# A change to a kernel

A Trainium2 kernel in raw Bass for eight cores. Each change is traced through the code before it is run; then its result is given, and at the end why.

## The inputs

From the reference program:

~~~python
kernel_name = 'mk_early_fusion_d1_tok_img4096_r4_9874d1'
~~~

The reference program's inputs, by name, type and shape, before any split over the cores:

~~~text
x: float32 [16, 128, 64, 2]
txt: float32 [16, 128, 1024]
L0_tok_log_dt: float32 [128]
L0_tok_B: float32 [128, 64, 2]
L0_tok_inv_A_real: float32 [128, 64]
L0_tok_A_imag: float32 [128, 64]
L0_attn_Win: float32 [128, 1024]
L0_attn_bin: float32 [128]
L0_attn_ln1_w: float32 [4, 128]
L0_attn_ln1_b: float32 [4, 128]
L0_attn_phz_re: float32 [4, 128]
L0_attn_phz_im: float32 [4, 128]
L0_attn_lc_re: float32 [4, 128]
L0_attn_lc_im: float32 [4, 128]
L0_attn_sc_lin: float32 [4, 128]
L0_attn_ln2_w: float32 [4, 128]
L0_attn_ln2_b: float32 [4, 128]
L0_attn_W1: float32 [4, 512, 128]
L0_attn_b1: float32 [4, 512]
L0_attn_W2: float32 [4, 128, 512]
L0_attn_b2: float32 [4, 128]
L0_attn_lnl_w: float32 [128]
L0_attn_lnl_b: float32 [128]
L0_attn_Wout: float32 [1024, 128]
L0_attn_bout: float32 [1024]
L0_ffn_gate_w: float32 [8, 1024]
L0_ffn_base_w: float32 [1024, 1024]
L0_ffn_base_b: float32 [1024]
L0_ffn_lora_A: float32 [8, 16, 1024]
L0_ffn_lora_B: float32 [8, 1024, 16]
~~~

## The kernel

This version passes the check below. Parts that the changes do not touch are left out, as marked.

~~~python
from contextlib import ExitStack
import numpy as np
import concourse.bass as bass
from concourse import mybir
F32 = mybir.dt.float32
F32R = mybir.dt.float32r
U32 = mybir.dt.uint32
ALU = mybir.AluOpType
ACT = mybir.ActivationFunctionType
AX = mybir.AxisListType
P = 128
CORES = 8
ALL_BATCH = 16
BATCH = ALL_BATCH // CORES
SEQ = 256
TOK = 128
VOC = 1024
KC = VOC // P
STATES = 64
DIM = 128
DFF = 512
FC = DFF // P
DEPTH = 4
EXPERTS = 8
RANK = 16
EPS = 1e-5
TILES = 2 * BATCH
# ... lines 28 to 38 left out
CA = BATCH * KC
POWERS = [P * a + NB * par for par in range(P // NB) for a in range(KC)]
# ... lines 41 to 48 left out
PI_IN = float(np.nextafter(np.float32(np.pi), np.float32(0)))
LN1_W, LN1_B, PHZ_RE, PHZ_IM, LC_RE, LC_IM, SC_LIN, LN2_W, LN2_B, B2, LNL_W, LNL_B = range(12)
N_VEC = 12
ER = EXPERTS * RANK
# ... lines 53 to 61 stand in the diff
WF_PIECE = N_WF // (LOADS * SPLITS)
assert WF_PIECE * LOADS * SPLITS == N_WF and WF_PIECE % 2 == 0
TILE_OF = [2 * b + 1 for b in range(BATCH)] + [2 * b for b in range(BATCH)]
assert BATCH == 2
# ... lines 66 to 71 left out
EARLY, EARLY_LAYERS = 8, 1
def double(eng, step, rot, products, layers, m, end):
    n_layers = layers.stop - layers.start
    while m < end:
        k = min(m, SEQ - 1 - m)
        here = lambda part: rot[:, part, layers, 1:1 + k]
        turn = lambda part: rot[:, part, layers, m:m + 1].to_broadcast([P, n_layers, k])
        part_of = lambda n: products[:, n, 0:n_layers * k].rearrange("p (l k) -> p l k", l=n_layers)
        step(*(eng.tensor_tensor(part_of(n), here(a), turn(b), ALU.mult)
               for n, (a, b) in enumerate(((0, 0), (1, 1), (0, 1), (1, 0)))))
        step(eng.tensor_tensor(rot[:, 0, layers, m + 1:m + 1 + k], part_of(0), part_of(1), ALU.subtract),
             eng.tensor_tensor(rot[:, 1, layers, m + 1:m + 1 + k], part_of(2), part_of(3), ALU.add))
        m *= 2
def double_one(eng, step, rot, products, l, m, end):
    while m < end:
        k = min(m, SEQ - 1 - m)
        here = lambda part: rot[:, part, l, 1:1 + k]
        turn = lambda part: rot[:, part, l, m:m + 1]
        step(*(eng.tensor_scalar(products[:, n, 0:k], here(1), turn(1 - n), None, ALU.mult) for n in range(2)))
        step(*(eng.scalar_tensor_tensor(rot[:, n, l, m + 1:m + 1 + k], here(0), turn(n), products[:, n, 0:k], ALU.mult, op)
               for n, op in enumerate((ALU.subtract, ALU.add))))
        m *= 2
def made(n, ring=RING):
    return n + (1 + ring)
def half(h):
    return slice(h * HALF, (h + 1) * HALF)
def half_made(n, h, ring=RING):
    return made(HALVES * n + h, HALVES * ring)
def free(n):
    return n + 1
def both_free(n):
    return HALVES * free(n)
def build(nc, log_dt, tok_a, tok_c, txt, win_n, bin_, vecs, b1, w1_t, w2_n, experts, row_bias, out):
    with ExitStack() as whole:
        def sb(ctx, name, shape, dt=F32):
            return ctx.enter_context(nc.sbuf_tensor(name, shape, dt))
        def psum(ctx, name, shape, dt=F32):
            return ctx.enter_context(nc.psum_tensor(name, shape, dt))
        def sem(ctx, name):
            return ctx.enter_context(nc.semaphore(name))
        hc = sb(whole, "hc", [P, BATCH, SEQ // P, DIM])
        row = sb(whole, "row", [P, TILES, VOC])
        ident = sb(whole, "ident", [P, P])
        center = sb(whole, "center", [P, P])
        center_sc = sb(whole, "center_sc", [P, DEPTH, P])
        minus_half = sb(whole, "minus_half", [P, 4])
        vec = sb(whole, "vec", [P, DEPTH, N_VEC])
        b1_sb = sb(whole, "b1_sb", [P, DEPTH, FC])
        w1 = sb(whole, "w1", [P, DEPTH, DFF])
        bin_row = sb(whole, "bin_row", [P, DIM])
        rot = sb(whole, "rot", [P, 2, DEPTH, SEQ])
        rotation_products = sb(whole, "rotation_products", [P, 4, P])
        rate = sb(whole, "rate", [P, DEPTH])
        kT = sb(whole, "kT", [P, CA, TOK])
        winc = sb(whole, "winc", [P, KC, DIM])
        state0 = sb(whole, "state0", [P, 2, DEPTH])
        w2_raw = sb(whole, "w2_raw", [P, DEPTH, DFF])
# ... lines 129 to 132 left out
        with ExitStack() as late:
            wf = sb(late, "wf", [P, 2, N_WF], F32R)
            layers_and_experts(nc, sb, psum, sem, experts, row_bias, row, hc, ident, center, center_sc, minus_half, vec, b1_sb,
                               w1, w2_raw, bin_row, rot, rotation_products, rate, state0, kT, winc, mv, wf, out)
def tokens_and_projection(nc, sb, psum, sem, log_dt, tok_a, tok_c, txt, win_n, bin_, vecs, b1, w1_t, w2_n,
                          hc, row, ident, center, center_sc, minus_half, vec, b1_sb, w1, w2_raw, bin_row, rot, rotation_products,
                          rate, state0, kT, winc, mv):
    with ExitStack() as ctx:
# ... lines 141 to 143 left out
        both = sb(ctx, "both", [P, 2, TOK, BATCH])
# ... lines 145 to 148 left out
        half = sb(ctx, "half", [P, DEPTH])
# ... lines 150 to 205 left out
        y2_made = sem(ctx, "y2_made")
# ... lines 207 to 242 left out
        def _(sp):
            sp.dma_start(ldt[:], log_dt.to_broadcast([P, TOK])).then_inc(par_in, 16)
            for part in (RE, IM):
                sp.dma_start(par[part], tok_a).then_inc(par_in, 16)
            sp.dma_start(vec[:], vecs).then_inc(vec_in, 16)
            for k in range(2):
                for part in (RE, IM):
                    sp.dma_start(c_in_sb[part, k], tok_c[k]).then_inc(c_in, 16)
            sp.dma_start(win[:], win_n).then_inc(win_in, 16)
            sp.dma_start(bin_sb[:], bin_).then_inc(win_in, 16)
            for b in range(BATCH):
                sp.dma_start(row[:, 2 * b + 1], txt[b]).then_inc(text_in[b], 16)
            sp.dma_start(b1_sb[:], b1).then_inc(ffn_in, 16)
            sp.dma_start(w1[:], w1_t).then_inc(ffn_in, 16)
            sp.dma_start(w2_raw[:], w2_n).then_inc(ffn_in, 16)
            sp.wait_ge(ffn_in, 48)
        @block.gpsimd
        def _(pool):
            count = [0]
            def step(*several):
                for ins in several:
                    count[0] += 1
                    ins.then_inc(pool_small, 1)
# ... lines 266 to 305 left out
            def expand_y(n):
# ... lines 307 to 310 left out
                pool.tensor_tensor(
                    y[:, n % RING_BLOCKS, 1], w_im[:, hs, NA:].unsqueeze(3).to_broadcast([P, H_BLOCK, NB1, NB0]),
                    n2[:, hs].unsqueeze(2).to_broadcast([P, H_BLOCK, NB1, NB0]), ALU.mult).then_inc(y2_made, 1)
# ... lines 314 to 326 left out
            pool.memset(half[:], 0.5).then_inc(consts, 1)
# ... lines 328 to 362 left out
        def _(dve):
            count = [0]
            def issue(ins):
                count[0] += 1
                ins.then_inc(dve_small, 1)
# ... lines 368 to 379 left out
            X, THETA, K, R, RHO, DT, EAR, T, OMT, EM1, E, S2, ER_, EI, PAR2, AR2, A2, Q, AR, TA = range(20)
# ... lines 381 to 411 left out
            dve.tensor_scalar(whole_turns, turns[:], ROUND, None, ALU.add).then_inc(rounded, 1)
# ... lines 413 to 417 left out
            dve.tensor_scalar(center[:], ident[:], -1.0 / DIM, None, ALU.add).then_inc(center_made, 1)
# ... lines 419 to 463 left out
            def expand(n):
# ... lines 465 to 480 left out
                dve.tensor_tensor(x[:, r], x_ps, x[:, r], ALU.add).then_inc(xs_made, 1)
# ... lines 482 to 492 left out
            def row_eps(at):
                dve.wait_ge(mv_made, at.stop)
                dve.tensor_scalar(var_eps[:, at], mv[:, at, 1], EPS, None, ALU.add).then_inc(ve_made, 1)
            def scale_items(i, of):
                dve.wait_ge(rstd_made, max(1, i - BATCH + 2))
                dve.scalar_tensor_tensor(place(hc, i), of, rstd[:, i:i + 1], bin_row[:], ALU.mult, ALU.add).then_inc(items_made, 1)
# ... lines 499 to 522 left out
        def _(act):
            X, THETA, K, R, RHO, DT, EAR, T, OMT, EM1, E, S2, ER_, EI = range(14)
# ... lines 525 to 530 left out
            act.activation(small[:, T], small[:, X], ACT.Tanh, scale=0.5).then_inc(act_small, 1)
# ... lines 532 to 534 left out
            def round_turns(q):
                act.wait_ge(turns_steps, q * TURN_STEPS + 1)
                act.wait_ge(dve_tables, TABLES * q)
                act.activation(whole_turns, turns[:], ACT.Copy, bias=ROUND).then_inc(rounded, 1)
            def sines(q):
# ... lines 540 to 544 left out
                def cosine(dst, part, at):
                    act.activation(dst, size_of_turn[part, :, at], ACT.Sin, scale=-TURN, bias=half_pi[part]).then_inc(trig_made, 1)
# ... lines 547 to 571 left out
            act.activation(winc[:].rearrange("p c d -> p (c d)"), win[:], ACT.Copy, scale=-1.0 / VOC, accum_out=win_mean[:]).then_inc(win_counted, 1)
            act.wait_ge(win_counted, 1)
            act.activation(win[:], win[:], ACT.Identity, bias=win_mean[:]).then_inc(win_centered, 1)
# ... lines 575 to 610 left out
        def _(pe):
            def expand(n):
# ... lines 613 to 616 left out
                pe.wait_ge(y2_made, n + 1)
# ... lines 618 to 632 left out
            def project(i):
# ... lines 634 to 639 left out
                for c in range(KC):
                    rows = xT[:, i, c] if i < BATCH else kT[:, (i - BATCH) * KC + c]
                    mm = pe.matmul(proj_bank[i], rows, winc[:, c], start=(c == 0), stop=(c == KC - 1))
                mm.then_inc(proj_done, 1)
            def center_weights():
                pe.wait_ge(center_made, 1)
                pe.wait_ge(win_centered, 1)
                for k, bank in enumerate(winc_bank):
                    for c in range(4):
                        at = slice((4 * k + c) * P, (4 * k + c + 1) * P)
                        mm = pe.matmul(bank[:, c], win[:, at], center[:], start=True, stop=True)
                    mm.then_inc(winc_done, 1)
# ... lines 652 to 654 left out
            def turn_text(k):
# ... lines 656 to 659 left out
                for c in range(4):
                    mm = pe.transpose(text_bank[k][:, c], row[:, 2 * b + 1, (4 * part + c) * P:(4 * part + c + 1) * P], ident[:])
# ... lines 662 to 665 left out
            center_weights()
# ... lines 667 to 675 left out
            for k in range(2):
                for c in range(4):
                    mm = pe.transpose(rows_bank[k][:, c], kT[:, 4 * k + c], ident[:])
                mm.then_inc(rows_turned, 1)
            project(BATCH)
def layers_and_experts(nc, sb, psum, sem, experts, row_bias, row, hc, ident, center, center_sc, minus_half, vec, b1_sb,
                       w1, w2_raw, bin_row, rot, rotation_products, rate, state0, kT, winc, mv, wf, out):
    with ExitStack() as ctx:
        def buf(name, shape, dt=F32):
# ... lines 685 to 693 stand in the diff
        xn = [buf(f"xn{n}", [P, CH, P]) for n in (1, 2)]
        w2c = buf("w2c", [P, DEPTH, FC, DIM])
# ... lines 696 to 701 stand in the diff
        y2 = buf("y2l", [P, SEQ])
        s = buf("s", [P, FC, SEQ])
        wf_raw = buf("wf_raw", [P, LOAD_RING - 1, SPLITS, WF_PIECE])
        bias = kT[:].rearrange("p a h -> p (a h)").rearrange("p (k v) -> p k v", k=2)
        late_stats = buf("late_stats", [P, HALVES, 6])
# ... lines 707 to 710 left out
        ag = buf("ag", [P, AG])
        z_hi = buf("z_hi", [P, RING, P], F32R)
        z_lo = buf("z_lo", [P, RING, P], F32R)
        r_stats = buf("r_stats", [P, HALVES, 6])
# ... lines 715 to 720 left out
        x_hi = buf("x_hi", [P, RING, VOC], F32R)
        x_lo = buf("x_lo", [P, RING, VOC], F32R)
# ... lines 723 to 734 left out
        banks = psum(ctx, "banks", [P, 8, 512])
        pair = lambda b: banks[:, b:b + 2].rearrange("p b v -> p (b v)")
        c_ps = [banks[:, b, 0:SEQ].rearrange("p (c d) -> p c d", c=CH) for b in (0, 3)]
        turned_y = banks[:, 1].rearrange("p (k l) -> p k l", k=2)
        gain = banks[:, 2].rearrange("p (k l) -> p k l", k=2)
        y = banks[:, 4, 0:SEQ]
        m_ps = [banks[:, 5 + j % 3, 0:SEQ] for j in range(FC)]
        low_ps = banks[:, 3, 0:P]
        level_ps = banks[:, 2, 0:1]
        ag_ps = banks[:, 0, 0:2 * AG].rearrange("p (k n) -> p k n", k=2)
        y_ps = pair(1)
        x_ps = pair(4)
# ... lines 747 to 756 stand in the diff
        late_rows_turned = sem(ctx, "late_rows_turned")
        late_rows_moved = sem(ctx, "late_rows_moved")
        late_counted = sem(ctx, "late_counted")
        late_aggregated = sem(ctx, "late_aggregated")
        late_ve_made = sem(ctx, "late_ve_made")
        late_rstd_made = sem(ctx, "late_rstd_made")
        late_projected = sem(ctx, "late_projected")
        late_items_made = sem(ctx, "late_items_made")
        weights_done = sem(ctx, "weights_done")
        weights_made = sem(ctx, "weights_made")
# ... lines 767 to 776 left out
        y2_made = sem(ctx, "y2l_made")
        m_done = sem(ctx, "m_done")
        s_made = sem(ctx, "s_made")
        load_in = [sem(ctx, f"load_in{r}") for r in range(LOAD_RING)]
        rot_steps = sem(ctx, "rot_steps")
        rot_dve_steps = sem(ctx, "rot_dve_steps")
        late_rotations = sem(ctx, "late_rotations")
        eps_made = sem(ctx, "eps_made")
        hi_made = sem(ctx, "hi_made")
        lo_made = sem(ctx, "lo_made")
        lo_dve_made = sem(ctx, "lo_dve_made")
        z_made = sem(ctx, "experts_z_made")
# ... lines 789 to 794 stand in the diff
        r_counted = sem(ctx, "experts_r_counted")
        r_aggregated = sem(ctx, "experts_r_aggregated")
        r_ve_made = sem(ctx, "experts_r_ve_made")
        r_rstd_made = sem(ctx, "experts_r_rstd_made")
        bias_counted = sem(ctx, "bias_counted")
        wout_counted = sem(ctx, "wout_counted")
# ... lines 801 to 819 left out
        result_made = sem(ctx, "experts_result_made")
        x_constants = sem(ctx, "experts_constants")
        x_waited = sem(ctx, "experts_waited")
# ... lines 823 to 829 stand in the diff
            return i % 2 == 0
        shared = w2_raw[:].rearrange("p l f -> p (l f)")[:, 0:SPLITS * WF_PIECE].rearrange("p (k w) -> p k w", k=SPLITS)
        def place_of(load):
            r = load % LOAD_RING
            return wf_raw[:, r] if r < LOAD_RING - 1 else shared
        def piece(n):
# ... lines 836 to 841 stand in the diff
        def carry(eng):
            eng.sem_inc(x_waited, 1)
        @block.sync
        def _(sp):
# ... lines 846 to 863 stand in the diff
            for t in range(TILES):
                for h in range(HALVES):
                    sp.wait_ge(result_made, half_made(t, h))
                    sp.dma_start(out[t // 2, (t % 2) * P:(t % 2 + 1) * P, half(h)], row[:, t, half(h)]).then_inc(stored, 16)
            sp.wait_ge(stored, 16 * TILES * HALVES)
        @block.gpsimd
        def _(pool):
# ... lines 871 to 877 left out
            def split_low(n):
                raw, at = piece(n)
                pool.wait_ge(hi_made, n + 1)
                pool.tensor_tensor(wf[:, 1, at], raw, wf[:, 0, at].bitcast(F32), ALU.subtract).then_inc(lo_made, 1)
# ... lines 882 to 887 stand in the diff
                pool.wait_ge(r_ve_made, t + 1)
                pool.tensor_tensor(r_rstd[:, t:t + 1], r_ve[:], minus_half[:, 0:1], ALU.pow).then_inc(r_rstd_made, 1)
            def row_bias(t):
                if t == 0:
                    pool.wait_ge(bias_in[1], 16)
                pool.wait_ge(row_level_made, t + 1)
                pool.tensor_tensor(row[:, t], row[:, t], bias[:, 1], ALU.add).then_inc(h2_b_made, 1)
            def slot(t, p, after):
                if t == 0:
                    biased_row(TILES - 1)
# ... lines 898 to 900 left out
            pool.memset(eps_part[:], (EPS / DIM) ** 0.5).then_inc(eps_made, 1)
            count = [0]
            def step(*several):
                for ins in several:
# ... lines 905 to 913 stand in the diff
                    row_rstd(0, one)
                if two is not None:
                    row_rstd(1, two)
                if not first_leads(i):
                    row_rstd(0, one)
                for n, (layers, have, want) in enumerate(late.get(i, [])):
                    double(pool, step, rot, rotation_products, layers, have, want)
# ... lines 921 to 937 stand in the diff
            biased_row(2)
            row_bias(0)
            slots(pool, slot)
        @block.vector
        def _(dve):
            count = [0]
            def step(*several):
                for ins in several:
                    count[0] += 1
                    ins.then_inc(rot_dve_steps, 1)
                dve.wait_ge(rot_dve_steps, count[0])
# ... lines 949 to 953 left out
            def split_low(n):
                raw, at = piece(n)
                dve.wait_ge(hi_made, n + 1)
                dve.tensor_tensor(wf[:, 1, at], raw, wf[:, 0, at].bitcast(F32), ALU.subtract).then_inc(lo_dve_made, 1)
# ... lines 958 to 961 left out
            def copy_second(u):
                dve.wait_ge(var_made[1], u + 1)
                dve.wait_ge(centered[1], u + 1)
                if u == 0:
                    dve.wait_ge(weights_made, 1)
                dve.tensor_tensor(hc[:, u % BATCH], c_ps[u % BATCH], b2_row[:, u // BATCH].unsqueeze(1).to_broadcast([P, CH, P]),
                                  ALU.add).then_inc(copied[1], 1)
            def late_row_stats():
                for h in range(HALVES):
                    dve.wait_ge(late_rows_turned, h + 1)
                    dve.bn_stats(late_stats[:, h], late_rows_ps[h]).then_inc(late_counted, 1)
            def late_row_moments():
                dve.wait_ge(late_counted, HALVES)
                dve.bn_aggr(late_mv, late_stats[:].rearrange("p a b -> p (a b)")).then_inc(late_aggregated, 1)
                dve.wait_ge(late_aggregated, 1)
                dve.tensor_scalar(late_ve[:], late_mv[:, 1:2], EPS, None, ALU.add).then_inc(late_ve_made, 1)
            def late_tokens():
                dve.wait_ge(late_projected, 1)
                dve.wait_ge(late_rstd_made, 1)
                dve.scalar_tensor_tensor(place(hc, LATE_TOKENS), late_proj_ps, late_rstd[:], bin_row[:], ALU.mult, ALU.add
                                         ).then_inc(late_items_made, 1)
            def gate_pick(t):
# ... lines 984 to 988 left out
                dve.tensor_tensor(ag[:], ag_ps[:, 0], ag[:], ALU.add).then_inc(ag_added, 1)
                dve.wait_ge(ag_added, made(t, 1))
                carry(dve)
                dve.max(top[:], ag[:, ER:AG]).then_inc(gate_steps, 1)
# ... lines 993 to 995 left out
                dve.max_index(top_at[:], top[:], ag[:, ER:AG]).then_inc(gate_steps, 1)
# ... lines 997 to 1001 left out
            def gate_weigh(t):
                g = t * GATE_STEPS
                dve.wait_ge(ratio_made, t + 1)
                dve.tensor_scalar(share[:, 0:1], ratio[:], -1.0, 1.0, ALU.mult, ALU.add).then_inc(gate_steps, 1)
                dve.tensor_scalar(share[:, 1:2], ratio[:], 1.0, None, ALU.add).then_inc(gate_steps, 1)
                dve.wait_ge(gate_steps, g + 7)
                dve.tensor_scalar(weight[:], picked[:, 0], share[:, 0:1], None, ALU.mult).then_inc(gate_steps, 1)
            def low_rank(t):
                g = t * GATE_STEPS
                dve.wait_ge(gate_steps, g + 9)
                dve.scalar_tensor_tensor(weight[:], picked[:, 1], share[:, 1:2], weight[:], ALU.mult, ALU.add).then_inc(weight_made, 1)
# ... lines 1013 to 1016 left out
            def finish(t, p):
                dve.wait_ge(h2_b_made, made(t))
                for h in range(HALVES):
                    dve.wait_ge(r_done, half_made(t, h, 1))
                    dve.scalar_tensor_tensor(row[:, t, half(h)], r_ps[:, half(h)], r_rstd[:, t:t + 1], row[:, t, half(h)],
                                             ALU.mult, ALU.add).then_inc(result_made, 1)
# ... lines 1023 to 1028 left out
            def wout_level():
                dve.wait_ge(wout_counted, 2)
                dve.tensor_tensor(wout_mean, sums[:, 1:2], sums[:, 2:3], ALU.add).then_inc(wout_mean_made, 1)
            def row_level(t):
                dve.wait_ge(level_done, t + 1)
                if t == 0:
                    dve.wait_ge(bias_counted, 1)
# ... lines 1036 to 1041 stand in the diff
                    dve.wait_ge(y_done, half_made(t, h, 1))
                    dve.scalar_tensor_tensor(row[:, t, half(h)], y_ps[:, half(h)], level[:, t:t + 1], row[:, t, half(h)],
                                             ALU.subtract, ALU.add).then_inc(h2_made, 1)
            def row_stats(t):
                for h in range(HALVES):
                    dve.wait_ge(h2_made, half_made(t, h, 1))
                    dve.bn_stats(r_stats[:, h], row[:, t, half(h)]).then_inc(r_counted, 1)
                dve.wait_ge(r_counted, HALVES * (t + 1))
# ... lines 1050 to 1053 left out
                dve.tensor_scalar(r_ve[:], r_mv[:, 1:2], EPS, None, ALU.add).then_inc(r_ve_made, 1)
            def row_low(t, p, hs=range(HALVES)):
                for h in hs:
                    dve.wait_ge(x_hi_made, half_made(t, h))
                    dve.tensor_tensor(x_lo[:, p, half(h)], x_ps[:, half(h)], x_hi[:, p, half(h)].bitcast(F32), ALU.subtract
# ... lines 1059 to 1062 left out
            def slot(t, p, after):
                gate_pick(t)
                gate_weigh(t)
                low_rank(t)
# ... lines 1067 to 1078 left out
            for l in range(EARLY_LAYERS):
                double_one(dve, step, rot, rotated, l, SEQ // 4, SEQ)
            for i in range(UNITS):
                one, two = halves(i)
                if first_leads(i):
                    if one >= BATCH:
                        copy_first(one)
                    normalize(0, one)
                if two is not None:
                    copy_second(two)
                    normalize(1, two)
                if not first_leads(i):
                    if one >= BATCH:
                        copy_first(one)
# ... lines 1093 to 1106 stand in the diff
                for part in range(2):
                    dve.wait_ge(turned_y_made, one + 1)
                    dve.tensor_tensor_scan(gain[:, part], rate[:, l:l + 1].to_broadcast([P, SEQ]), turned_y[:, part],
                                           state0[:, part, l:l + 1], ALU.mult, ALU.add).then_inc(gain_made, 1)
                if i == 0:
                    late_tokens()
                if one > 0:
                    dve.wait_ge(centered[1], one)
# ... lines 1115 to 1122 stand in the diff
            dve.sem_inc(x_lo_made, HALVES * RING)
            dve.sem_inc(result_made, HALVES * RING)
            dve.wait_ge(x_constants, 1)
            normalize(0, UNITS)
            copy_second(UNITS - 1)
            normalize(1, UNITS - 1)
# ... lines 1129 to 1138 left out
            normalize(0, UNITS + 1)
# ... lines 1140 to 1142 left out
        def _(act):
            def variance(k, u):
# ... lines 1145 to 1147 left out
                for c in range(CH):
                    ins = act.activation(squares[k][:, c], c_ps[u % BATCH][:, c], ACT.Square, scale=DIM ** -0.5,
                                         bias=eps_part[:], accum_out=var[k][:, c:c + 1])
                ins.then_inc(var_made[k], 1)
            def split_high(n):
                load, k = divmod(n, SPLITS)
                raw, at = piece(n)
                if k == 0:
                    act.wait_ge(load_in[load % LOAD_RING], 16 * (load // LOAD_RING + 1))
                act.activation(wf[:, 0, at], raw, ACT.Copy).then_inc(hi_made, 1)
            def move_weights(k):
                act.wait_ge(weights_done, k + 1)
                dst = b2_row[:] if k == 0 else w2c[:, k - 1]
                act.activation(dst, weights_ps[k], ACT.Copy).then_inc(weights_made, 1)
            def scaled_second(u):
                l = u // BATCH
                act.wait_ge(turned[1], u + 1)
                if u > 0:
                    act.wait_ge(m_done, FC * u)
                act.activation(y2[:], t_ps(1, u), ACT.Identity, bias=vec[:, l, LN2_B:LN2_B + 1],
                               scale=vec[:, l, LN2_W:LN2_W + 1]).then_inc(y2_made, 1)
            def hidden_silu(u):
                l = u // BATCH
                for j in range(FC):
                    act.wait_ge(m_done, FC * u + j + 1)
                    if u > 0:
                        act.wait_ge(centered[0], BATCH + u)
                    act.activation(s[:, j], m_ps[j], ACT.Silu, bias=b1_sb[:, l, j:j + 1]).then_inc(s_made, 1)
            def ahead_z(t):
                u = UNITS + t // 2
                act.wait_ge(turned[0], u + 1)
                act.wait_ge(centered[1], UNITS)
                if t >= RING:
                    act.wait_ge(z_lo_made, t - RING + 1)
                act.activation(z[:, t % RING], t_ps(0, u)[:, (t % 2) * P:(t % 2 + 1) * P], ACT.Identity, bias=vec[:, 0, LNL_B:LNL_B + 1],
# ... lines 1183 to 1188 left out
            def ahead_x(t, p):
                act.wait_ge(ag_base_done, free(t))
                for h in range(HALVES):
                    act.wait_ge(x_turned, half_made(t, h, 1))
# ... lines 1193 to 1207 stand in the diff
                act.wait_ge(x_turned, both_free(t + 1))
                act.wait_ge(r_counted, HALVES * (t + 1))
                act.activation(row[:, t], row[:, t], ACT.Identity, bias=level[:, t:t + 1]).then_inc(row_level_made, 1)
# ... lines 1211 to 1227 left out
            for i in range(UNITS):
                one, two = halves(i)
                if first_leads(i):
                    variance(0, one)
                if two is not None:
                    variance(1, two)
                if not first_leads(i):
                    variance(0, one)
                if i == 0:
                    for h in range(HALVES):
                        act.wait_ge(late_counted, h + 1)
# ... lines 1239 to 1248 stand in the diff
                act.wait_ge(turned[0], one + 1)
                if one > 0:
                    act.wait_ge(turned_y_made, one)
                act.activation(y, t_ps(0, one), ACT.Silu, bias=vec[:, l, LN1_B:LN1_B + 1],
                               scale=vec[:, l, LN1_W:LN1_W + 1]).then_inc(y_made, 1)
                if two is not None and first_leads(i):
                    scaled_second(two)
                if i == 0:
                    for k in range(3):
# ... lines 1258 to 1269 stand in the diff
            ahead_z(0)
            ahead_z_hi(0)
            scaled_second(UNITS - 1)
# ... lines 1273 to 1279 stand in the diff
            slots(act, slot)
        @block.tensor
        def _(pe):
            def keep_clock(n, bank):
                for _ in range(n):
                    pe.matmul(banks[:, bank, SEQ:SEQ + P], ident[:], ident[:], start=True, stop=True)
# ... lines 1286 to 1289 left out
            def state_before_mix(u):
                pe.wait_ge(xn_made[0], u + 1)
                if u >= BATCH:
                    pe.wait_ge(copied[0], u - BATCH + 1)
                add_state(u % BATCH, False)
            def center_mix(u):
                for part, conv in enumerate((conv_re, conv_im)):
                    pe.wait_ge(conv_made, 2 * u + part + 1)
                    for c in range(CH):
                        mm = pe.matmul(c_ps[u % BATCH][:, c], conv[:, c * P:(c + 1) * P], center_sc[:, u // BATCH], start=False,
                                       stop=(part == 1 and c == CH - 1))
# ... lines 1301 to 1306 stand in the diff
                mm.then_inc(turned[k], 1)
            def center_weights(k):
                if k < 2:
                    pe.wait_ge(late_rows_moved, k + 1)
                else:
                    pe.wait_ge(weights_made, k - 1)
                for c in range(FC):
# ... lines 1314 to 1325 stand in the diff
            def state_before_back(u):
                pe.wait_ge(xn_made[1], u + 1)
                pe.wait_ge(copied[1], u + 1)
                add_state(u % BATCH, False)
            def back(u, js=range(FC)):
                l = u // BATCH
                for j in js:
                    pe.wait_ge(s_made, FC * u + j + 1)
                    for c in range(CH):
                        mm = pe.matmul(c_ps[u % BATCH][:, c], s[:, j, c * P:(c + 1) * P], w2c[:, l, j], start=False,
                                       stop=(j == FC - 1 and c == CH - 1))
                if js[-1] == FC - 1:
                    mm.then_inc(centered[0], 1)
            late_kT = kT[:, KC:2 * KC]
            def late_turn():
                per = KC // HALVES
                for h in range(HALVES):
# ... lines 1343 to 1345 left out
            def late_project():
                for c in range(KC):
                    mm = pe.matmul(late_proj_ps, late_kT[:, c], winc[:, c], start=(c == 0), stop=(c == KC - 1))
                mm.then_inc(late_projected, 1)
            def wide(dst, x_hi_c, x_lo_c, at, start, stop, hs=range(HALVES), x_lo_at=None):
                for k, (x, lo) in enumerate(((x_hi_c, False), (x_hi_c, True), (x_lo_c, False))):
                    if k == 2 and x_lo_at is not None:
                        pe.wait_ge(x_lo_made, x_lo_at)
                    for h in hs:
                        w = wf[:, int(lo), at + h * HALF:at + (h + 1) * HALF]
                        mm = pe.matmul(dst[:, half(h)], x, w, start=(start and k == 0), stop=(stop and k == 2))
# ... lines 1357 to 1364 stand in the diff
                pe.matmul(level_ps, z[:, t % RING], wout_mean, start=True, stop=True).then_inc(level_done, 1)
                pe.wait_ge(z_lo_made, t + 1)
                for h in range(HALVES):
                    if h == HALVES - 1:
                        pe.wait_ge(level_made, t + 1)
                    wide(y_ps, z_hi[:, t % RING], z_lo[:, t % RING], WF_OUT, True, True, [h]).then_inc(y_done, 1)
            def turn_rows(t, hs=range(HALVES)):
                pe.wait_ge(x_lo_made, HALVES * (t + RING))
                for h in hs:
                    pe.wait_ge(h2_made, half_made(t, h, 1))
                    for c in range(h * KC // HALVES, (h + 1) * KC // HALVES):
                        mm = pe.transpose(x_ps[:, c * P:(c + 1) * P], row[:, t, c * P:(c + 1) * P], ident[:])
                    mm.then_inc(x_turned, 1)
            def low_and_gate(t, p):
                pe.wait_ge(ag_added, free(t))
                for c in range(KC):
                    if c % (KC // HALVES) == 0:
                        pe.wait_ge(x_lo_made, half_made(t, c // (KC // HALVES)))
                    cs = slice(c * P, (c + 1) * P)
                    w = wf[:, :, WF_AG + c * AG:WF_AG + (c + 1) * AG]
                    if c == 0:
                        pe.matmul(ag_ps, x_hi[:, p, cs], w, start=True, stop=False)
                    pe.matmul(ag_ps[:, 0], x_lo[:, p, cs], w[:, 0], start=False, stop=False)
                    if c > 0:
# ... lines 1389 to 1394 stand in the diff
                for c in chunks:
                    cs = slice(c * P, (c + 1) * P)
                    mm = wide(r_ps, x_hi[:, p, cs], x_lo[:, p, cs], WF_BASE + c * VOC, c == 0, False, hs,
                              half_made(t, 0) if c == 0 else None)
                    if c == KC - 1 and hs[-1] == HALVES - 1:
# ... lines 1400 to 1406 left out
            def low_output(t, h):
                pe.wait_ge(low_lo_made, made(t, 1))
                wide(r_ps, low_hi[:], low_lo[:], WF_B, False, True, [h]).then_inc(r_done, 1)
            def slot(t, p, after):
# ... lines 1411 to 1413 left out
                if t == 0:
                    low_and_gate(t, p)
                    turn_normal(0, UNITS + 1)
# ... lines 1417 to 1425 left out
                for h in range(HALVES):
                    base(t, p, [7], [h])
                    low_output(t, h)
            for i in range(UNITS):
                one, two = halves(i)
                if i == 0:
# ... lines 1432 to 1457 stand in the diff
                    pe.wait_ge(late_items_made, 1)
                    first_of(1)
                center_mix(one)
                if two is not None and first_leads(i):
                    back(two)
            for n in (ag_done, low_turned):
                pe.sem_inc(n, 1)
            for n in (y_done, x_turned, r_done):
                pe.sem_inc(n, HALVES)
            pe.sem_inc(ag_base_done, RING)
            keep_clock(6, 4)
            turn_normal(0, UNITS)
            turn_normal(1, UNITS - 1)
            state_before_back(UNITS - 1)
            output(0)
            hidden(UNITS - 1)
            turn_rows(0, [0])
            back(UNITS - 1)
# ... lines 1476 to 1478 left out
def kernel(x, txt, L0_tok_log_dt, L0_tok_B, L0_tok_inv_A_real, L0_tok_A_imag, L0_attn_Win, L0_attn_bin,
           L0_attn_ln1_w, L0_attn_ln1_b, L0_attn_phz_re, L0_attn_phz_im, L0_attn_lc_re, L0_attn_lc_im,
           L0_attn_sc_lin, L0_attn_ln2_w, L0_attn_ln2_b, L0_attn_W1, L0_attn_b1, L0_attn_W2, L0_attn_b2,
           L0_attn_lnl_w, L0_attn_lnl_b, L0_attn_Wout, L0_attn_bout, L0_ffn_gate_w, L0_ffn_base_w,
# ... lines 1483 to 1485 left out
    arr = np.asarray
    per_layer = [L0_attn_ln1_w, L0_attn_ln1_b, L0_attn_phz_re, L0_attn_phz_im, L0_attn_lc_re, L0_attn_lc_im,
                 L0_attn_sc_lin, L0_attn_ln2_w, L0_attn_ln2_b, L0_attn_b2]
    once = [np.broadcast_to(arr(v), (DEPTH, DIM)) for v in (L0_attn_lnl_w, L0_attn_lnl_b)]
    def chunked(w):
        w = arr(w)
        return w.reshape(-1, P, w.shape[-1]).transpose(1, 0, 2)
    low_rank = np.concatenate([arr(L0_ffn_lora_A).reshape(EXPERTS * RANK, VOC), arr(L0_ffn_gate_w)], axis=0)
    laid_out = {
        "log_dt": arr(L0_tok_log_dt).reshape(1, TOK),
        "tok_a": np.stack([arr(L0_tok_inv_A_real).T, arr(L0_tok_A_imag).T, arr(L0_tok_B)[..., 0].T,
                           arr(L0_tok_B)[..., 1].T], axis=1),
        "win_n": arr(L0_attn_Win),
        "bin_": arr(L0_attn_bin).reshape(DIM, 1),
        "vecs": np.stack([arr(v) for v in per_layer] + once).transpose(2, 1, 0),
        "b1": arr(L0_attn_b1).reshape(DEPTH, FC, P).transpose(2, 0, 1),
# ... lines 1502 to 1508 stand in the diff
    by_core = []
    for core in range(CORES):
        mine = slice(core * BATCH, (core + 1) * BATCH)
        by_core.append({**laid_out, "tok_c": arr(x)[mine].transpose(3, 2, 1, 0), "txt": arr(txt)[mine]})
# ... lines 1513 to 1516 left out
    args.append(nc.dram_tensor("out", (BATCH, SEQ, VOC), F32, kind="ExternalOutput").ap())
# ... lines 1518 to 1521 left out
~~~

## The check

Each version is built for the chip and then run in the instruction-level simulator with its race detector on. The run must end, and the outputs must be finite and agree with the reference within bounds. A version can fail by a data race, a semaphore race, a deadlock, NaN or inf, wrong values, a read of memory that it has not written, or a refusal by the build. The simulator fills memory that was never written with NaN and refuses most reads of bytes that still belong to an earlier tile.

## Change 1, to the kernel above

~~~diff
--- before.py
+++ after.py
@@ -53,9 +53,9 @@
 AG = ER + EXPERTS
 HALF = 512
 HALVES = VOC // HALF
-WF_BASE, WF_AG = 0, KC * VOC
-WF_OUT = WF_AG + KC * AG
-WF_B = WF_OUT + VOC
+WF_OUT, WF_BASE = 0, VOC
+WF_AG = WF_BASE + KC * VOC
+WF_B = WF_AG + KC * AG
 N_WF = WF_B + VOC
 LOADS, SPLITS = DEPTH * BATCH, 3
 LOAD_RING = 4
@@ -685,9 +685,7 @@
             return sb(ctx, name, shape, dt)
         CH = SEQ // P
         UNITS = DEPTH * BATCH
-        PIECES = LOADS * SPLITS
-        GROUP = 4
-        assert PIECES == GROUP * (UNITS - 2)
+        assert LOADS == UNITS
         squares = [buf(f"squares{n}", [P, CH, P]) for n in (1, 2)]
         var = [buf(f"var{n}", [P, CH]) for n in (1, 2)]
         rstd = [buf(f"l_rstd{n}", [P, CH]) for n in (1, 2)]
@@ -696,6 +694,7 @@
         b2_row = buf("b2_row", [P, DEPTH, DIM])
         conv_im = buf("conv_im", [P, SEQ])
         rotated = conv_im[:].rearrange("p (k m) -> p k m", k=2)
+        rotated_late = kT[:, KC:KC + 2]
         conv_re = buf("conv_re", [P, SEQ])
         warm = buf("layers_warm", [P, 1])
         eps_part = buf("eps_part", [P, 1])
@@ -747,10 +746,10 @@
         r_ps = pair(6)
         late_proj_ps = banks[:, 5, 0:P]
         late_rows_ps = [banks[:, b] for b in (6, 7)]
-        weights_ps = [banks[:, 6 + k % 2].rearrange("p (c d) -> p c d", d=DIM) for k in range(1 + DEPTH)]
+        weights_ps = [banks[:, b].rearrange("p (c d) -> p c d", d=DIM) for b in (6, 7, 6, 5, 6)]
         def t_ps(k, u):
             if u < UNITS - 1:
-                return banks[:, 1 if k else 2, 0:SEQ]
+                return banks[:, 7, SEQ:2 * SEQ] if k else banks[:, 2, 0:SEQ]
             if k:
                 return banks[:, 4, SEQ:2 * SEQ] if u == UNITS - 1 else None
             return banks[:, 2, 0:SEQ] if u == UNITS - 1 else banks[:, 0 if u == UNITS else 3, SEQ:2 * SEQ]
@@ -789,6 +788,7 @@
         z_hi_made = sem(ctx, "experts_z_hi_made")
         z_lo_made = sem(ctx, "experts_z_lo_made")
         row_b_made = sem(ctx, "experts_row_b_made")
+        row_half_made = sem(ctx, "experts_row_half_made")
         y_done = sem(ctx, "experts_y_done")
         h2_made = sem(ctx, "experts_h2_made")
         h2_b_made = sem(ctx, "experts_h2_b_made")
@@ -823,7 +823,7 @@
         bias_in = [sem(ctx, f"experts_bias_in{k}") for k in range(2)]
         stored = sem(ctx, "stored")
         block = ctx.enter_context(nc.Block())
-        LATE_NEEDED = [0, 2, 4, 5]
+        LATE_NEEDED = [0, 1, 3, 4]
         def halves(i):
             return (i if i < UNITS else None), (i - 1 if i > 0 else None)
         def first_leads(i):
@@ -836,6 +836,8 @@
             load, k = divmod(n, SPLITS)
             return place_of(load)[:, k], slice(n * WF_PIECE, (n + 1) * WF_PIECE)
         GATE_STEPS = 9
+        POOL_LOWS, PIECES = SPLITS - 1, LOADS * SPLITS
+        ROT_DVE_STEPS = 4 * 2 * (EARLY_LAYERS + 1)
         def slots(eng, slot):
             for t in range(TILES):
                 slot(t, t % RING, min(2, TILES - 1 - t))
@@ -846,18 +848,16 @@
             def load_bias(k):
                 sp.dma_start(bias[:, k], row_bias[k:k + 1].to_broadcast([P, VOC])).then_inc(bias_in[k], 16)
             for n in range(LOADS):
-                if n == 1:
+                if n == LOAD_RING - 1:
                     load_bias(0)
-                if n == LOAD_RING - 1:
                     sp.wait_ge(weights_done, 1 + DEPTH)
                 if n == LOAD_RING + 1:
                     sp.wait_ge(late_projected, 1)
+                    sp.wait_ge(rot_dve_steps, ROT_DVE_STEPS)
                     load_bias(1)
                 if n >= LOAD_RING:
-                    done = SPLITS * (n - LOAD_RING + 1)
-                    sp.wait_ge(lo_made, done - done // GROUP)
-                    if done >= GROUP:
-                        sp.wait_ge(lo_dve_made, done // GROUP)
+                    sp.wait_ge(lo_made, POOL_LOWS * (n - LOAD_RING + 1))
+                    sp.wait_ge(lo_dve_made, n - LOAD_RING + 1)
                 at = SPLITS * WF_PIECE
                 sp.dma_start(place_of(n), experts[:, n * at:(n + 1) * at].rearrange("p (k w) -> p k w", k=SPLITS)
                              ).then_inc(load_in[n % LOAD_RING], 16)
@@ -882,6 +882,13 @@
             def late_row_rstd():
                 pool.wait_ge(late_ve_made, 1)
                 pool.tensor_tensor(late_rstd[:], late_ve[:], minus_half[:, 0:1], ALU.pow).then_inc(late_rstd_made, 1)
+            def biased_half(t, h):
+                pool.wait_ge(bias_in[0], 16)
+                ins = pool.tensor_tensor(row[:, t, half(h)], row[:, t, half(h)], bias[:, 0, half(h)], ALU.add)
+                if h == HALVES - 1:
+                    ins.then_inc(row_b_made, 1)
+                else:
+                    ins.then_inc(row_half_made, 1)
             def biased_row(t):
                 pool.tensor_tensor(row[:, t], row[:, t], bias[:, 0], ALU.add).then_inc(row_b_made, 1)
             def row_scale(t):
@@ -905,9 +912,8 @@
                     count[0] += 1
                     ins.then_inc(rot_steps, 1)
                 pool.wait_ge(rot_steps, count[0])
-            late = {0: [(slice(EARLY_LAYERS, DEPTH), SEQ // 8, SEQ // 4), (slice(1, 2), SEQ // 4, SEQ)],
-                    1: [(slice(2, DEPTH), SEQ // 4, SEQ // 2), (slice(2, 3), SEQ // 2, SEQ)],
-                    2: [(slice(3, 4), SEQ // 2, SEQ)]}
+            late = {0: [(slice(EARLY_LAYERS, DEPTH), SEQ // 8, SEQ // 4), (slice(2, DEPTH), SEQ // 4, SEQ // 2)],
+                    1: [(slice(2, 3), SEQ // 2, SEQ), (slice(3, 4), SEQ // 2, SEQ)]}
             for i in range(UNITS):
                 one, two = halves(i)
                 if first_leads(i):
@@ -921,17 +927,19 @@
                     pool.sem_inc(late_rotations, 1)
                     if i == 0 and n == 0:
                         late_row_rstd()
-                if i >= 2:
-                    for k in range(GROUP - 1):
-                        split_low((i - 2) * GROUP + k)
-                if i == UNITS - 1:
-                    pool.wait_ge(bias_in[0], 16)
-                    biased_row(0)
+                if i > 0:
+                    for k in range(POOL_LOWS):
+                        split_low((i - 1) * SPLITS + k)
+                if i >= UNITS - HALVES:
+                    biased_half(0, i - (UNITS - HALVES))
+            split_low(PIECES - SPLITS)
             pool.sem_inc(row_b_made, RING)
             pool.sem_inc(h2_b_made, RING)
             row_rstd(0, UNITS)
             row_rstd(1, UNITS - 1)
             pool.wait_ge(z_lo_made, 2)
+            for k in range(1, SPLITS):
+                split_low(PIECES - SPLITS + k)
             biased_row(1)
             row_scale(0)
             row_rstd(0, UNITS + 1)
@@ -1036,6 +1044,7 @@
                 at = TILE_OF.index(t)
                 dve.scalar_tensor_tensor(level[:, t:t + 1], level_ps, bias_mean, mv[:, at, 0:1], ALU.add, ALU.add).then_inc(level_made, 1)
             def residual(t):
+                dve.wait_ge(row_half_made, 1)
                 dve.wait_ge(row_b_made, made(t))
                 dve.wait_ge(level_made, t + 1)
                 for h in range(HALVES):
@@ -1093,14 +1102,10 @@
                     normalize(0, one)
                 if i == 0:
                     late_row_stats()
-                if i >= 2 and not first_leads(i):
-                    split_low((i - 1) * GROUP - 1)
                 l = one // BATCH
                 if one % BATCH == 0 and l >= EARLY_LAYERS:
                     dve.wait_ge(late_rotations, LATE_NEEDED[l])
                 dve.wait_ge(y_made, one + 1)
-                if two is not None:
-                    dve.wait_ge(y2_made, two + 1)
                 dve.tensor_tensor(turned_y, y.unsqueeze(1).to_broadcast([P, 2, SEQ]), rot[:, :, l], ALU.mult).then_inc(turned_y_made, 1)
                 if i == 0:
                     late_row_moments()
@@ -1115,8 +1120,12 @@
                 for part, conv in enumerate((conv_re[:], conv_im[:])):
                     dve.wait_ge(gain_made, 2 * one + part + 1)
                     dve.tensor_tensor(conv, gain[:, part], rot[:, part, l], ALU.mult).then_inc(conv_made, 1)
-                if i >= 2 and first_leads(i):
-                    split_low((i - 1) * GROUP - 1)
+                if i > 0:
+                    split_low(i * SPLITS - 1)
+                if i == 1:
+                    dve.wait_ge(late_projected, 1)
+                    dve.wait_ge(late_rotations, 1)
+                    double_one(dve, step, rot, rotated_late, 1, SEQ // 4, SEQ)
             for n in (ag_added, low_made, low_lo_made):
                 dve.sem_inc(n, 1)
             dve.sem_inc(h2_made, HALVES)
@@ -1193,15 +1202,15 @@
                     act.activation(x_hi[:, p, half(h)], x_ps[:, half(h)], ACT.Copy).then_inc(x_hi_made, 1)
             def bias_sum():
                 act.wait_ge(bias_in[0], 16)
+                act.wait_ge(wout_counted, 2)
                 act.activation(x_hi[:, 0], bias[:, 0], ACT.Copy, scale=1.0 / VOC, accum_out=bias_mean).then_inc(bias_counted, 1)
             def wout_sum(k):
                 if k == 0:
-                    act.wait_ge(bias_counted, 1)
-                    act.wait_ge(hi_made, PIECES)
+                    act.wait_ge(hi_made, SPLITS)
                 else:
                     act.wait_ge(wout_counted, 1)
-                    act.wait_ge(lo_made, PIECES - PIECES // GROUP)
-                    act.wait_ge(lo_dve_made, PIECES // GROUP)
+                    act.wait_ge(lo_made, POOL_LOWS)
+                    act.wait_ge(lo_dve_made, 1)
                 act.activation(x_hi[:, 0], wf[:, k, WF_OUT:WF_OUT + VOC].bitcast(F32), ACT.Copy, scale=1.0 / VOC,
                                accum_out=sums[:, 1 + k:2 + k]).then_inc(wout_counted, 1)
             def level_back(t):
@@ -1239,10 +1248,8 @@
                         act.activation(row[:, TILE_OF[LATE_TOKENS], half(h)], late_rows_ps[h], ACT.Copy).then_inc(late_rows_moved, 1)
                 if 1 <= i <= 2:
                     move_weights(2 + i)
-                if 0 < i < UNITS - 1:
-                    split_high((i - 1) * GROUP)
-                if i == UNITS - 1:
-                    wout_sum(0)
+                if i > 0:
+                    split_high(i * SPLITS)
                 if two is not None and not first_leads(i):
                     scaled_second(two)
                 l = one // BATCH
@@ -1258,12 +1265,14 @@
                         move_weights(k)
                 if two is not None:
                     hidden_silu(two)
-                if 0 < i < UNITS - 1:
-                    for k in range(1, GROUP):
-                        split_high((i - 1) * GROUP + k)
+                for k in range(1 if i > 0 else 0, SPLITS):
+                    split_high(i * SPLITS + k)
                 if i == 2:
+                    wout_sum(0)
+                if i == 3:
+                    wout_sum(1)
+                if i == UNITS - 1:
                     bias_sum()
-            wout_sum(1)
             act.sem_inc(x_hi_made, HALVES * RING)
             variance(0, UNITS)
             variance(1, UNITS - 1)
@@ -1273,7 +1282,7 @@
             ahead_z(1)
             ahead_z_hi(1)
             hidden_silu(UNITS - 1)
-            act.wait_ge(wout_counted, 2)
+            act.wait_ge(bias_counted, 1)
             ahead_x(0, 0)
             variance(0, UNITS + 1)
             level_back(0)
@@ -1301,6 +1310,8 @@
                 mm.then_inc(centered[1], 1)
             def turn_normal(k, u):
                 pe.wait_ge(xn_made[k], u + 1)
+                if k and u > 0:
+                    pe.wait_ge(s_made, FC * u)
                 dst = t_ps(k, u)
                 for c in range(CH):
                     mm = pe.transpose(dst[:, c * P:(c + 1) * P], xn[k][:, c], ident[:])
@@ -1314,12 +1325,12 @@
                     w = vec[:, c, B2:B2 + 1].to_broadcast([P, P]) if k == 0 else w2_raw[:, k - 1, c * P:(c + 1) * P]
                     mm = pe.matmul(weights_ps[k][:, c], w, center[:], start=True, stop=True)
                 mm.then_inc(weights_done, 1)
-            def hidden(u):
+            def hidden(u, js=range(FC)):
                 l = u // BATCH
                 pe.wait_ge(y2_made, u + 1)
                 if u > 0:
                     pe.wait_ge(s_made, FC * u)
-                for j in range(FC):
+                for j in js:
                     if j >= 3:
                         pe.wait_ge(s_made, FC * u + j - 2)
                     pe.matmul(m_ps[j], w1[:, l, j * P:(j + 1) * P], y2[:], start=True, stop=True).then_inc(m_done, 1)
@@ -1357,8 +1368,8 @@
                 return mm
             def output(t):
                 if t == 0:
-                    pe.wait_ge(lo_made, PIECES - PIECES // GROUP)
-                    pe.wait_ge(lo_dve_made, PIECES // GROUP)
+                    pe.wait_ge(lo_made, POOL_LOWS)
+                    pe.wait_ge(lo_dve_made, 1)
                     pe.wait_ge(wout_mean_made, 1)
                 pe.wait_ge(z_made, t + 1)
                 pe.wait_ge(h2_made, both_free(t))
@@ -1389,6 +1400,9 @@
                         mm = pe.matmul(ag_ps, x_hi[:, p, cs], w, start=False, stop=c == KC - 1)
                 mm.then_inc(ag_done, 1)
             def base(t, p, chunks, hs=range(HALVES)):
+                if t == 0 and chunks[0] == 0:
+                    pe.wait_ge(lo_made, PIECES - LOADS + 1)
+                    pe.wait_ge(lo_dve_made, LOADS - 1)
                 if chunks[0] == 0:
                     pe.wait_ge(result_made, HALVES * (t + RING))
                     pe.wait_ge(x_hi_made, half_made(t, 0))
@@ -1432,26 +1446,29 @@
                     first_of(0)
                     late_turn()
                     late_project()
-                if i == 1:
-                    center_weights(3)
-                if i == 2:
-                    center_weights(4)
-                if i >= 2:
-                    keep_clock(4 if i == 2 else 6, 7)
+                if 1 <= i <= 2:
+                    center_weights(2 + i)
                 if first_leads(i):
+                    if i >= 2:
+                        keep_clock(4, 6)
                     turn_normal(0, one)
-                if two is not None:
+                    state_before_mix(one)
+                    if two is not None:
+                        turn_normal(1, two)
+                        state_before_back(two)
+                        if i == 2:
+                            pe.wait_ge(weights_made, 3 + i)
+                        hidden(two)
+                else:
                     turn_normal(1, two)
                     state_before_back(two)
-                if not first_leads(i):
+                    if i == 1:
+                        pe.wait_ge(weights_made, 3 + i)
+                    hidden(two, [0])
                     turn_normal(0, one)
-                if two is not None:
-                    if i <= 2:
-                        pe.wait_ge(weights_made, 3 + i)
-                    hidden(two)
-                if two is not None and not first_leads(i):
+                    hidden(two, range(1, FC))
                     back(two)
-                state_before_mix(one)
+                    state_before_mix(one)
                 if i == 0:
                     for k in range(3):
                         center_weights(k)
@@ -1502,7 +1519,7 @@
         "w1_t": arr(L0_attn_W1).transpose(2, 0, 1),
         "w2_n": arr(L0_attn_W2).transpose(1, 0, 2),
         "experts": np.concatenate([chunked(w).reshape(P, -1) for w in (
-            arr(L0_ffn_base_w).T, low_rank.T, arr(L0_attn_Wout).T,
+            arr(L0_attn_Wout).T, arr(L0_ffn_base_w).T, low_rank.T,
             arr(L0_ffn_lora_B).transpose(0, 2, 1).reshape(EXPERTS * RANK, VOC))], axis=1),
         "row_bias": np.stack([arr(L0_attn_bout), arr(L0_ffn_base_b)]),
     }
~~~

### Trace

1. The hunks, in order.
- WF layout: Wout moves to columns 0..1023, then base, AG and B.
- The `GROUP` constants go, and `rotated_late = kT[:, KC:KC + 2]` is added.
- `weights_ps` takes banks 6, 7, 6, 5, 6, and `t_ps(1, u)` moves from bank 1 to bank 7, columns 256..511.
- `row_half_made`, `LATE_NEEDED`, `POOL_LOWS` and `ROT_DVE_STEPS` are added or altered.
- SP: bias 0 loads at n = 3, with new lo and rotation waits.
- Pool: `biased_half`, a shorter `late`, and new `split_low` places.
- DVE: a `row_half_made` wait, the `y2_made` wait dropped, `split_low` moved, and `double_one` for layer 1 at i = 1.
- ACT: `wout_sum` moves earlier, `bias_sum` later, and there are three `split_high` per unit.
- PE: an `s_made` wait in `turn_normal`, `hidden` by `js`, new lo waits, and a reordered unit loop with `keep_clock(4, 6)`.
- Host: `experts` is concatenated in the new order.

2. WF layout. KC = 8 and AG = 136, so WF_BASE = 1024, WF_AG = 9216, WF_B = 10304 and N_WF = 11328. Over 24 pieces that is 472 columns each, which is even. The host order Wout, base, low_rank, B matches. Wout ends at 1024, inside the first load's 1416 columns.

3. Piece counts. ACT does pieces 3i, 3i+1 and 3i+2 in unit i.
- Pool at i = 1 takes 0 and 1, at i = 4 takes 9 and 10, at i = 7 takes 18 and 19; then 21, 22 and 23 follow, 17 in all.
- DVE takes 2, 5, ..., 20, which is 7.
- The `base` waits, `PIECES - LOADS + 1` = 17 and `LOADS - 1` = 7, agree.
- SP at n = 4 waits for 2 and 1; at n = 7 it waits for 8 and 4, which is load 3 finished.

The slots are reused only after their readers.

4. Rotations. Does DVE read `rot` of layer 1 before Pool has doubled it to 64? `late[0][0]` is m = 32 for layers 1 to 3 (3 × 32 = 96 products). DVE waits for `late_rotations` 1, which Pool raises after it. Pool's next entry covers layers 2 and 3 with 2 × 64 = 128 products, disjoint from layer 1. `LATE_NEEDED` 1, 3, 4 matches the four entries.

5. `rotated_late` lies in `late_kT`, which PE reads in `late_project`. DVE does `wait_ge(late_projected, 1)` first. Each `double_one` runs m = 64 and 128 with 4 increments each, so two layers give 16 = `ROT_DVE_STEPS`. SP waits for that before `load_bias(1)` overwrites those bytes. No cycle arises: load 5 is first read in unit 5, after DVE's rotation at i = 1.

6. `row_b_made`: `biased_half(0, 1)` raises it once, and `sem_inc` adds RING. `residual(0)` needs 1 + RING, and `row_half_made` covers the first half. Both halves wait for `bias_in[0]`.

7. Sums. `wout_sum(0)` waits for three highs, and `wout_sum(1)` waits for `lo_made` 2 and `lo_dve_made` 1. `bias_sum` waits for `wout_counted` 2, and ACT waits for `bias_counted` before `ahead_x` reuses `x_hi`. These close. Whether `base(0, ...)` with chunk 0 precedes `low_and_gate(0)` on PE sits in unprinted lines, so it is left open.

8. The dropped `y2_made` wait on DVE. It kept `turned_y` (bank 1) away from `t_ps(1)`, which also lay in bank 1. Now `t_ps(1)` is in bank 7, so the reason for the wait is gone. In bank 7 it meets `m_ps[2]`: `turn_normal` waits for `s_made` FC * u, so ACT has finished the previous unit's reads. `hidden` waits for `y2_made`, so ACT has finished reading the turned values before m_ps[2] is written.

9. Weights at i = 0 and 1.
- k = 0 and k = 1 wait for `late_rows_moved`.
- k = 2 on bank 6 waits for `weights_made` 1.
- k = 3 on bank 5 follows `late_items_made`, so `late_proj_ps` has been read, and it waits for `weights_made` 2, so bank 7 has been read as well.
- At i = 1, `pe.wait_ge(weights_made, 3 + i)` is 4 before `hidden(two, [0])` writes bank 5.

All ordered.

10. Weights at i = 2. `center_weights(4)` waits for `weights_made` 3 and writes `weights_ps[4]`, bank 6, four chunks of 128 columns: the whole bank. Its last matmul raises `weights_done` to 5. ACT's `move_weights(4)` does `act.wait_ge(weights_done, k + 1)` and then reads all of bank 6 into `w2c[:, 3]`.

11. What does PE issue next? `first_leads(2)` is true (`i % 2 == 0`), so `if i >= 2: keep_clock(4, 6)` runs at once. `keep_clock` is four matmuls into `banks[:, bank, SEQ:SEQ + P]`, that is bank 6, columns 256..383, with `start=True` and no wait. Those columns are chunk c = 2 of `weights_ps[4]`.

12. Does any wait place `keep_clock` after ACT's read? The new loop has `pe.wait_ge(weights_made, 3 + i)`, 5 at i = 2, but it stands just before `hidden(two)`, after `keep_clock`, `turn_normal(0, one)`, `state_before_mix`, `turn_normal(1, two)` and `state_before_back`. The last wait before `keep_clock` is `weights_made` 3, which concerns the copy of k = 2. The removed code used bank 7 for `keep_clock`; there the only weights chunk, k = 3, had been waited for by `weights_made` 4 at i = 1. Bank 6 has no such cover for k = 4.

13. Consequence. PE's writes to bank 6 and ACT's read of the same bank and columns are unordered. The Trainium skill's PSUM page says that a TensorE write and a ScalarE read on one bank and quadrant at once raise a collision, and that matmuls start and complete in program order. So chunk 2 is replaced by identity data straight after being written, unless ACT reads sooner. Later even units run `keep_clock(4, 6)` against `m_ps[1]` in bank 6, but there `back` of the previous unit has waited for its `s_made`, so only i = 2 is exposed.

14. Ranking. The fault at i = 2 is present on every schedule as a missing order between PE and ACT. Wrong values in layer 3's W2 would follow, but the race detector should meet the unordered overlap first. The expected result is a data race in PSUM bank 6 between the clock-keeping matmuls and ACT's copy of the last centered weights.

Verdict before the run: it fails with a data race (chance of passing: 4 in 100).

### Result

The version failed with a data race.

~~~text
PsumBankConflict: PSUM bank conflict (core 0): Activation READ(banks) and the earlier PE WRITE(banks) both use PSUM bank 6, partitions 0-31, and nothing orders them: the earlier instruction is PE instruction #256 and engine Activation is only synchronized with PE instructions through #252.
Prior Instruction I-2078 :  PE Matmult out=[dt.float32@banks_set+3328:[[4096, 128], [1, 128]]] in=[dt.float32@ident_set:[[128, 128], [1, 128]], dt.float32@ident_set:[[128, 128], [1, 128]]] start_tensor_calc=True stop_tensor_calc=True tile_size=(128, 128) tile_position=(0, 0) 
Current Instruction I-1694 : ACT Activation wait:S[weights_done]>=5 out=[dt.float32@w2c_set+1536:[[2048, 128], [1, 512]]] in=[dt.float32@banks_set+3072:[[4096, 128], [1, 512]], 0, 1, 0] func=ActivationFunctionType.Copy  update:S[weights_made]++1
~~~

## Trying a fix

Steps 11 and 12 found it: PE #256 is the last `keep_clock(4, 6)` matmul, and ACT's copy, at `weights_done` 5, is ordered only through #252, `center_weights(4)`. A repair needs a bank with no pending reader; bank 7 keeps the clock matmuls ahead of ACT's copy.

~~~diff
--- before.py
+++ after.py
@@ -1451,5 +1451,5 @@
                 if first_leads(i):
                     if i >= 2:
-                        keep_clock(4, 6)
+                        keep_clock(4, 7)
                     turn_normal(0, one)
                     state_before_mix(one)
~~~

At i = 2 bank 7's weights were covered by `weights_made` 4, its turned values by `y2_made` 1, and `m_ps[2]` by the `s_made` 4 that `back(0)` awaited. Units 4 and 6 have the same cover from the previous `hidden` and `back`. Later ACT reads follow later PE increments. No count or size changes. The remaining risk is a second fault hidden so far, chiefly in the left-out expert slots, where the order of `base` and `low_and_gate` is not printed. Chance of passing: 88 in 100.

The patched version passed the check.

The simulator reports no unordered access in the patched version, which was not run on a chip. "A repair needs a bank with no pending reader" is too strict: a wait for `weights_made` 5 ahead of the clock matmuls would also order them after ACT's copy in bank 6 (not run). Bank 7 cures the fault, adds no wait, and gives up only the change's move of `keep_clock` to bank 6. "keeps the clock matmuls ahead of ACT's copy" overstates: they are issued without waiting for it, and nothing orders the two. The forecast's doubt about left-out expert slots raised nothing.

## Why change 1 failed

The rule comes from the message and from the Trainium skill's PSUM page: a TensorE write and a ScalarE read of one bank and quadrant must be ordered, whatever the columns. Before the change the clock matmuls wrote bank 7, whose copies of k = 1 and k = 3 were both finished once PE had waited for `weights_made` 4. A chip would be harmed too: matmuls complete in program order, so chunk 2 is overwritten with identity products unless ACT reads earlier, and an overlap raises a collision (not run).

The trace in hindsight. The trace's forecast was right. Steps 10 to 12 decided it, and the offsets in the message confirm steps 10 and 11.

Step 12 reads the waits of the new loop rightly. It has one slip, which changes nothing: k = 3 was not the only weights chunk in the old bank 7, since `6 + k % 2` put k = 1 there too; `weights_made` 4 covers both.

Step 7 left the order of `base` and `low_and_gate` open on left-out lines; the pass of the patched version shows that the simulator finds no fault there, nor in the steps that the trace closed.

To carry over. When dummy clock-keeping matmuls are moved to another PSUM bank, check in each unit whether that bank still holds a result that another engine has yet to copy, and whether the wait for that copy comes before them.
